# A change to a kernel

A Trainium2 kernel in raw Bass. Each change is traced through the code before it is run; then its result is given, and at the end why.

## The inputs

From the reference program:

~~~python
kernel_name = 'mk_seq_preln_d1_jaxref_r4_7b5705'
_drawn_inputs = setup_inputs
def setup_inputs(seed: int=0):
    np.random.seed(seed)
    _w = jnp.asarray
    def _L0_attn_setup():
        import jax, jax.numpy as jnp
        import numpy as np
        D_MODEL = 512
        N_HEADS = 32
        N_KV_HEADS = 8
        D_K = D_MODEL // N_HEADS
        REPS = N_HEADS // N_KV_HEADS
        B, S = (2, 512)
        key = jax.random.key(seed)
        ks = jax.random.split(key, 6)
        sd = 1.0 / np.sqrt(D_MODEL)
        return {'x': jax.random.normal(ks[0], (B, S, D_MODEL), jnp.float32), 'Wq': jax.random.normal(ks[1], (D_MODEL, N_HEADS * D_K), jnp.float32) * sd, 'bq': jnp.zeros((N_HEADS * D_K,), jnp.float32), 'Wk': jax.random.normal(ks[2], (D_MODEL, N_KV_HEADS * D_K), jnp.float32) * sd, 'bk': jnp.zeros((N_KV_HEADS * D_K,), jnp.float32), 'Wv': jax.random.normal(ks[3], (D_MODEL, N_KV_HEADS * D_K), jnp.float32) * sd, 'bv': jnp.zeros((N_KV_HEADS * D_K,), jnp.float32), 'Wo': jax.random.normal(ks[4], (N_HEADS * D_K, D_MODEL), jnp.float32) * sd, 'bo': jnp.zeros((D_MODEL,), jnp.float32)}
    _L0_attn_in = _L0_attn_setup()
    def _L0_ffn_setup():
        import jax, jax.numpy as jnp
        import numpy as np
        NUM_EXPERTS_PER_TOK = 2
        key = jax.random.key(seed)
        k1, k2, k3, k4 = jax.random.split(key, 4)
        B, S, D, O, E = (4, 512, 512, 512, 8)
        x = jax.random.normal(k1, (B, S, D), dtype=jnp.float32)
        gate_w = jax.random.normal(k2, (E, D), dtype=jnp.float32) * (1.0 / np.sqrt(D))
        expert_w = jax.random.normal(k3, (E, O, D), dtype=jnp.float32) * (1.0 / np.sqrt(D))
        expert_b = jax.random.normal(k4, (E, O), dtype=jnp.float32) * 0.01
        return {'x': x, 'gate_w': gate_w, 'expert_w': expert_w, 'expert_b': expert_b}
    _L0_ffn_in = _L0_ffn_setup()
    _d = {'L0_attn_x': _L0_attn_in['x'], 'L0_attn_Wq': _L0_attn_in['Wq'], 'L0_attn_bq': _L0_attn_in['bq'], 'L0_attn_Wk': _L0_attn_in['Wk'], 'L0_attn_bk': _L0_attn_in['bk'], 'L0_attn_Wv': _L0_attn_in['Wv'], 'L0_attn_bv': _L0_attn_in['bv'], 'L0_attn_Wo': _L0_attn_in['Wo'], 'L0_attn_bo': _L0_attn_in['bo'], 'L0_ffn_gate_w': _L0_ffn_in['gate_w'], 'L0_ffn_expert_w': _L0_ffn_in['expert_w'], 'L0_ffn_expert_b': _L0_ffn_in['expert_b']}
    _x0 = _d['L0_attn_x']
    _d['L0_attn_x'] = jax.random.normal(jax.random.fold_in(jax.random.key(seed), 1), (1, 2048, 512), dtype=_x0.dtype)
    del _x0
    return _d
def setup_inputs(seed=0):
    import zlib
    import numpy as np
    out = dict(_drawn_inputs(seed))
    spreads = {'L0_attn_bq': (0.0, 0.312),
     'L0_attn_bk': (0.0, 0.8),
     'L0_attn_bv': (0.0, 0.1),
     'L0_attn_bo': (0.0, 0.1)}
    factors = {'L0_ffn_expert_b': 8.0}
    for name, (base, spread) in spreads.items():
        noise = np.random.default_rng([zlib.crc32(name.encode()), seed]).standard_normal(out[name].shape)
        drawn = base * np.exp(spread * noise) if base else spread * noise
        out[name] = jnp.asarray(drawn.astype(out[name].dtype))
    for name, factor in factors.items():
        out[name] = (out[name] * factor).astype(out[name].dtype)
    return out
~~~

## The kernel

This version passes the check below. Parts that the changes do not touch are left out, as marked.

~~~python
from contextlib import ExitStack
import concourse.bass as bass
from concourse import mybir
ALU = mybir.AluOpType
ACT = mybir.ActivationFunctionType
AX = mybir.AxisListType
F32 = mybir.dt.float32
BF16 = mybir.dt.bfloat16
U32 = mybir.dt.uint32
F32R = mybir.dt.float32r
P = 128
EPS = 1e-5
def preln_attention_moe(nc, x, Wq, bq, Wk, bk, Wv, bv, Wo, bo, gate_w, expert_w, expert_b, out):
    _, T, D = x.shape
    E = gate_w.shape[1]
    KVD = Wk.shape[1]
    DK = 16
    G = KVD // DK
    REP = D // KVD
    KD = D // P
    CH = 512
    NC = T // CH
    TT = CH // P
    NKT = T // P
    NKC = T // CH
    N = G * NC
    SCALE = DK ** -0.5
    CROW = 3 * DK
    ROWS = CROW + 2
    HALVES = (0, 64)
    NQD = NKD = 3 * len(HALVES)
    PROJ = [(0, 0)] + [(0, u) for u in range(1, 5)] + [(c, 0) for c in range(1, NC)]
    EARLY = len(PROJ)
    PROJ += [(c, u) for c in range(1, NC) for u in range(1, 5)]
    PROJ_BANK = [u if p < EARLY else [0, 1, 6, 7][u - 1] for p, (c, u) in enumerate(PROJ)]
    SLOTS = 4
    KSLOTS = 4
    BEHIND = 2
    SPLIT, MAX_T = 9, 10
    PRING = 16
    UNITS = NKT * REP
    SBANKS = [0, 1, 7]
    RING = [("score", u) for u in range(UNITS)]
# ... lines 44 to 46 left out
    MUNITS = REP * TT * NKC // 2
    AHEAD = MUNITS - 2 * SPLIT
    def maximum_of(i, kt):
        return (i + 1, AHEAD + 2 * kt) if kt < SPLIT else (i + 2, 2 * (kt - SPLIT))
    NS = 2 * T // P + E - 1
    SR = 4
    slots_x = nc.dram_tensor("slots_x", [NS * P, D], F32).ap()
    slots_y = nc.dram_tensor("slots_y", [NS * P, D], F32).ap()
    q_parts = nc.dram_tensor("q_parts", [2, D, T], F32).ap()
    k_parts = nc.dram_tensor("k_parts", [2, KVD, T], F32).ap()
    at_parts = nc.dram_tensor("at_parts", [2, D, T], F32).ap()
    sums_rec = nc.dram_tensor("sums_rec", [REP, CH], F32).ap()
    x_t = x.rearrange("a (n p) d -> p (a n) d", p=P)
    out_t = out.rearrange("a (n p) d -> p (a n) d", p=P)
    with ExitStack() as ctx:
        def sb(name, shape, dt=F32):
            return ctx.enter_context(nc.sbuf_tensor(name, shape, dt))
        def sem(name):
            return ctx.enter_context(nc.semaphore(name))
        bank = ctx.enter_context(nc.psum_tensor("bank", [P, 8, CH], F32))
# ... lines 67 to 70 left out
        bq_sb = sb("bq_sb", [P, KD])
        bk_sb = sb("bk_sb", [P, 1])
        bo_sb = sb("bo_sb", [P, D])
        ones = sb("ones", [P, P])
        before = sb("before", [P, P])
# ... lines 76 to 88 left out
        eps_sb = sb("eps_sb", [P, 1])
        table_warm = sb("table_warm", [P, 2])
# ... lines 91 to 104 left out
        def in_turn(*turns):
            made = []
            for turn in turns:
                with ExitStack() as stack:
                    made.append([stack.enter_context(nc.sbuf_tensor(name, shape, dt)) for name, shape, dt in turn])
            return made
        (xT, parts, qf), = in_turn(
            [("xT", [P, NC, KD, CH], F32), ("parts", [P, 5, 2, CH], F32R), ("qf", [P, 5, CH], F32)])
        with nc.sbuf_tensor("we_raw", [P, E, KD, D], F32) as we_raw:
# ... lines 114 to 138 left out
        (x_all,), (q_st, k_st, arena_p, v_all) = in_turn(
            [("x_all", [P, NKT, D], F32)],
            [("q_st", [P, SLOTS, REP, CH], F32R),
             ("k_st", [P, KSLOTS, T], F32R),
             ("arena_p", [P, 8192], F32),
             ("v_all", [P, NKT, KVD], F32)])
        x2_all = sb("x2_all", [P, NKT, D])
        ORDER = [3, 4, 5, 6, 0, 1, 2, 7]
        EA = 6
# ... lines 148 to 159 left out
        wv_sb = arena_p[:, 6656:7168].rearrange("p (k n) -> p k n", k=KD)
        bv_sb = arena_p[:, 7168:7680].rearrange("p (t n) -> p t n", t=TT)
# ... lines 162 to 165 left out
        wa_dma = sem("wa_dma")
        wo_dma = sem("wo_dma")
        wc_dma = sem("wc_dma")
        consts = sem("consts")
# ... lines 170 to 178 left out
        proj_evac = sem("proj_evac")
        v_full = sem("v_full")
        v_evac = sem("v_evac")
        hi_ready = sem("hi_ready")
        parts_ready = sem("parts_ready")
        parts_stored = sem("parts_stored")
# ... lines 185 to 187 left out
        q_dma = sem("q_dma")
# ... lines 189 to 201 left out
        shift_dma = sem("shift_dma")
        o_ready = sem("o_ready")
# ... lines 204 to 210 left out
        o_lo = sem("o_lo")
# ... lines 212 to 219 left out
        x2_ready = sem("x2_ready")
# ... lines 221 to 260 left out
        def ring_bank(entry):
            return SBANKS[RING.index(entry) % len(SBANKS)]
        B_MAX = ring_bank(("maxima", 0))
        block = ctx.enter_context(nc.Block())
        @block.gpsimd
        def _(pool):
# ... lines 267 to 281 left out
                      allow_small_or_imprecise_dtypes=True).then_inc(pool_step, 1)
            pool.iota(slot_no[:, :, :], [[1, NS], [0, E]], base=0, channel_multiplier=0,
                      allow_small_or_imprecise_dtypes=True).then_inc(pool_step, 1)
            pool.wait_ge(eye_ready, 1)
            pool.affine_select(out=before_tile[:, :, :], in_=before_tile[:, :, :], compare_op=ALU.is_gt, fill=0.0,
                               base=0, pattern=[[E, NKT + 1], [0, E]], channel_multiplier=-1).then_inc(pool_step, 1)
            pool.dma_start(wo_raw[:, :, :], Wo.rearrange("(k p) n -> p k n", p=P)).then_inc(wo_dma, 16)
            pool.wait_ge(pool_step, 10)
            pool.wait_ge(ident_ready, 1)
            for r in HALVES:
                for slot in range(KSLOTS):
                    pool.dma_start(k_st[r + CROW:r + ROWS, slot, :].rearrange("p (r s) -> p r s", s=P).bitcast(F32),
                                   ones[0:2, :].unsqueeze(1).to_broadcast([2, T // P, P])).then_inc(ones_ready, 16)
            pool.memset(rec_b[:, :], 1.0).then_inc(pool_step, 1)
            def place_values(g):
                pool.tensor_copy(v_cur[:, :, 0:DK], v_all[:, :, bass.ds(g * DK, DK)]).then_inc(v_ready, 1)
            for p, (c, u) in enumerate(PROJ):
                if p == EARLY + 4:
                    pool.wait_ge(parts_ready, p)
                    pool.wait_ge(v_evac, NC)
                    place_values(0)
                    pool.wait_ge(v_ready, 1)
                pool.wait_ge(hi_ready, p + 1)
                pool.tensor_tensor(parts[:, u, 1, :], qf[:, u, :], parts[:, u, 0, :].bitcast(F32),
                                   ALU.subtract).then_inc(parts_ready, 1)
            pool.wait_ge(parts_stored, 16 * len(PROJ))
            pool.dma_start(bo_sb[:, :], bo.partition_broadcast(P)).then_inc(wc_dma, 16)
            pool.wait_ge(consts, 6)
            pool.dma_start(wg_sb[:, :, 0:E], gate_w.rearrange("(k p) n -> p k n", p=P)).then_inc(wc_dma, 16)
            pool.wait_ge(proj_full, len(PROJ))
            def load_expert(e):
                pool.dma_start(we_raw[:, bass.ds(e, 1), :, :].squeeze(1),
                               expert_w[bass.ds(e, 1)].squeeze(0).rearrange("(k p) n -> p k n", p=P)).then_inc(wc_dma, 16)
# ... lines 315 to 317 left out
            def divide_outputs(i):
                g, qc = (i - 1) // NC, (i - 1) % NC
                pool.wait_ge(o_ready, i + 1)
                for h in range(REP):
                    row = 32 * h + DK
# ... lines 323 to 342 left out
            def shift_lo(j):
                pool.wait_ge(max_read, j)
                pool.tensor_tensor(shift[:, 1, :], negated, shift[:, 0, :].bitcast(F32), ALU.subtract).then_inc(neg_ready, 1)
            def residual(c):
                pool.wait_ge(s_full, UNITS * (N - NC + c + 1))
                pool.dma_start(x2_all[:, c * TT:(c + 1) * TT, :], x_t[:, c * TT:(c + 1) * TT, :]).then_inc(xr_dma, 16)
            def add_bias_o(c):
                pool.wait_ge(xr_dma, 16 * (c + 1))
                for t in range(TT):
                    tile = x2_all[:, c * TT + t, :]
                    pool.tensor_tensor(tile, tile, bo_sb[:, :], ALU.add).then_inc(xb_ready, 1)
# ... lines 354 to 383 left out
            for b in range(SR):
                pool.wait_ge(ys_dma[b], 16 * (len(range(b, NS, SR)) + 1))
            pool.wait_ge(xt_evac, 2 + NS)
            for n in range(NKT):
# ... lines 388 to 393 left out
        def _(sp):
            for t in range(TT):
                sp.dma_start(x_all[:, t, :], x_t[:, t, :]).then_inc(x0_dma[t], 16)
            for t in range(TT):
                sp.wait_ge(x0_dma[t], 16)
                sp.sem_inc(x_ready, 1)
            sp.wait_ge(wa_dma, 16 * 9)
            for c in range(1, NC):
                sp.dma_start(x_all[:, c * TT:(c + 1) * TT, :], x_t[:, c * TT:(c + 1) * TT, :]).then_inc(x_dma[c], 16)
            for c in range(1, NC):
                sp.wait_ge(x_dma[c], 16)
                sp.sem_inc(x_ready, 1)
            def wait_first(s, value):
                sp.wait_ge(s, value)
                sp.sem_inc(sp_passed, 1)
            def store_parts(p):
                c, u = PROJ[p]
                sp.wait_ge(parts_ready, p + 1)
                dst = k_parts if u == 0 else q_parts[:, (u - 1) * P:u * P, :]
                sp.dma_start(dst[:, :, c * CH:(c + 1) * CH].rearrange("a p s -> p a s"),
                             parts[:, u, :, :].bitcast(F32)).then_inc(parts_stored, 16)
            def load_keys(g, done):
                src = [k_parts[a].rearrange("(g d) s -> g d s", d=DK)[g] for a in range(2)]
                for r in HALVES:
                    for row, a in ((0, 0), (DK, 0), (2 * DK, 1)):
                        sp.dma_start(k_st[r + row:r + row + DK, g % KSLOTS, :].bitcast(F32), src[a]).then_inc(done, 16)
            def load_queries(j):
                g, qc, slot = j // NC, j % NC, j % SLOTS
                src = [q_parts[a].rearrange("(f d) s -> d f s", d=DK)[:, g * REP:(g + 1) * REP, qc * CH:(qc + 1) * CH]
                       for a in range(2)]
                for r in HALVES:
                    for row, a in ((0, 0), (DK, 1), (2 * DK, 0)):
                        sp.dma_start(q_st[r + row:r + row + DK, slot, :, :].bitcast(F32), src[a]).then_inc(q_dma, 16)
                sp.wait_ge(q_dma, 16 * NQD * (j + 1))
            def place_shift(j):
                sp.wait_ge(neg_ready, 1 + j + 1)
                for r in HALVES:
                    for a in range(2):
                        dst = q_st[r + CROW + a:r + CROW + a + 1, j % SLOTS, :, :].bitcast(F32)
                        sp.dma_start(dst.rearrange("o h (t q) -> o (h t) q", t=TT),
                                     shift[:, a, :].bitcast(F32)).then_inc(shift_dma, 16)
                sp.wait_ge(shift_dma, 1 + 64 * (j + 1))
            def load_attention(c):
                sp.wait_ge(o_dma, 16 * REP * (N - NC + c + 1))
                if c == 1:
                    sp.wait_ge(v_ready, G)
                elif c >= 2:
                    sp.wait_ge(wo_full, TT * (c - 1))
                for a in range(2):
                    sp.dma_start(at_hl[c % 2][a][:, :, :].bitcast(F32),
                                 at_parts[a].rearrange("(k p) t -> p k t", p=P)[:, :, c * CH:(c + 1) * CH]).then_inc(at_dma[c % 2], 16)
            for p in range(EARLY):
                store_parts(p)
            sp.wait_ge(parts_stored, 16 * EARLY)
            load_keys(0, k0_dma)
            load_queries(0)
            for c in range(1, NC):
                for p in range(EARLY + 4 * (c - 1), EARLY + 4 * c):
                    store_parts(p)
                if c == NC - 2:
                    place_shift(0)
                sp.wait_ge(parts_stored, 16 * (EARLY + 4 * c))
                load_queries(c)
            for g in range(1, KSLOTS):
# ... lines 458 to 469 left out
            def load_slots(s, b):
                sp.dma_start(xs[:, b, :], slots_x[bass.ds(s * P, P), :]).then_inc(xs_dma[b], 16)
            def store_slots(s, b):
                wait_first(y_evac, SR + s + 1)
                sp.dma_start(slots_y[bass.ds(s * P, P), :], ys[:, b, :]).then_inc(ys_dma[b], 16)
# ... lines 475 to 490 left out
                sp.dma_start(out_t[:, bass.ds(n, 1), :], x2_all[:, bass.ds(n, 1), :]).then_inc(out_dma, 16)
            sp.wait_ge(out_dma, 16 * NKT)
        @block.scalar
        def _(act):
            for s, n in ((t_evac, 2), (p_ready, 3)):
                act.sem_inc(s, n)
            act.wait_ge(x_ready, 2)
            act.dma_start(wk_sb[:, :, :], Wk.rearrange("(k p) n -> p k n", p=P)).then_inc(wa_dma, 16)
            act.dma_start(wq_sb[:, :, :], Wq.rearrange("(k p) n -> p k n", p=P)).then_inc(wa_dma, 16)
            act.dma_start(wv_sb[:, :, :], Wv.rearrange("(k p) n -> p k n", p=P)).then_inc(wa_dma, 16)
            act.dma_start(bq_sb[:, :], bq).then_inc(wa_dma, 16)
            act.dma_start(bk_sb[:, :], bk).then_inc(wa_dma, 16)
            for t in range(TT):
                act.dma_start(bv_sb[:, t, :], bv.partition_broadcast(P)).then_inc(wa_dma, 16)
            act.wait_ge(consts, 1)
            def deviation(c):
                act.wait_ge(mv_ready, c + 1)
                act.activation(std[:, :], mv[:, :, 1], ACT.Sqrt, bias=eps_sb[:, 0:1]).then_inc(std_ready, 1)
            def evacuate_transposes(c):
                for t in range(TT):
                    act.wait_ge(t_full, c * TT + t + 1)
                    act.activation(xT[:, c, :, t * P:(t + 1) * P],
                                   bank[:, 6 + t % 2, :].rearrange("p (k s) -> p k s", k=KD),
                                   ACT.Copy).then_inc(t_evac, 1)
            def evacuate_projection(p):
                u = PROJ[p][1]
                act.wait_ge(proj_full, p + 1)
                bias = bk_sb[:, 0:1] if u == 0 else bq_sb[:, u - 1:u]
                act.activation(qf[:, u, :], bank[:, PROJ_BANK[p], :], ACT.Identity, bias=bias).then_inc(proj_evac, 1)
                act.wait_ge(proj_evac, p + 1)
                act.activation(parts[:, u, 0, :], qf[:, u, :], ACT.Copy).then_inc(hi_ready, 1)
            act.activation(table_warm[:, 0:1], eps_sb[:, :], ACT.Sqrt)
            deviation(0)
            evacuate_transposes(0)
            act.wait_ge(wa_dma, 16 * 9)
            deviation(1)
            for p in range(5):
                evacuate_projection(p)
            for c in range(1, NC):
                evacuate_transposes(c)
                if c < NC - 1:
                    deviation(c + 1)
                act.wait_ge(parts_stored, 16 * (4 + c))
                evacuate_projection(4 + c)
            for p in range(EARLY, len(PROJ)):
                if PROJ[p][1] == 1:
                    act.wait_ge(parts_stored, 16 * p)
                evacuate_projection(p)
                if p == EARLY + 3:
                    act.wait_ge(wo_dma, 16)
                    act.activation(wo_hi[:, :, :], wo_raw[:, :, :], ACT.Copy).then_inc(wo_split, 1)
                    act.activation(table_warm[:, 1:2], eps_sb[:, :], ACT.Exp)
            def copy_outputs(i):
                act.wait_ge(pv_done, PRING // REP + NKT * i)
                act.wait_ge(o_lo, 1 + i)
                act.activation(o_acc[:, :], bank[:, 6, :], ACT.Copy).then_inc(o_ready, 1)
            def negate_maxima(j):
                maxima = bank[0:REP * TT, B_MAX, 0:P]
                act.wait_ge(mT_full, j + 1)
                act.wait_ge(shift_dma, 1 + 64 * j)
                act.activation(shift[:, 0, :], maxima, ACT.Copy, scale=-1.0).then_inc(neg_hi, 1)
                act.wait_ge(neg_hi, j)
                act.activation(negated, maxima, ACT.Copy, scale=-1.0).then_inc(max_read, 1)
            def round_(i, last):
                for u in range(UNITS):
                    if u == REP * (BEHIND - 1) + 3:
                        copy_outputs(i)
                    if u == REP * (MAX_T + 1) and not last:
                        negate_maxima(i + 1)
                    act.wait_ge(s_full, UNITS * i + u + 1)
                    if u % REP == 0:
                        act.wait_ge(pv_done, NKT * i + u // REP + 1)
                    act.activation(probs[:, u % PRING, :], bank[:, ring_bank(("score", u)), :],
                                   ACT.Exp, scale=SCALE).then_inc(p_ready, 1)
            with act.Fori(0, N - 1) as i:
                round_(i, False)
            round_(N - 1, True)
            copy_outputs(N)
            def hi(dst, src):
                return act.activation(dst, src, ACT.Copy)
            def expert_hi(e):
                hi(we_hi[:, e, :, :], we_raw[:, e, :, :]).then_inc(we_split, 1)
            def gate_evac(g):
                act.wait_ge(gt_full, g + 1)
                act.activation(xgT[:, g % 2, :, :], bank[:, g % 2, :].rearrange("p (k s) -> p k s", k=KD),
                               ACT.Copy).then_inc(gt_evac, 1)
            def logits_evac(k):
                act.wait_ge(lg_full, k + 1)
                act.wait_ge(o_lo, 2 + N)
                act.activation(lgT[:, :], bank[:, 6, :], ACT.Copy).then_inc(lgT_ready, 1)
            def deviation2(n):
                act.wait_ge(var_ready, n + 1)
                act.activation(std2[:, n:n + 1], mv2[:, n, 1:2], ACT.Sqrt, bias=eps_sb[:, 0:1]).then_inc(std2_ready, 1)
# ... lines 584 to 599 left out
            def transposed_hi(q, b):
                act.wait_ge(xt_full, q + 1)
                hi(x2T_hi[:, b, :, :], bank[:, 5 + b, :].rearrange("p (k s) -> p k s", k=KD)).then_inc(xt_hi, 1)
            def output_evac(s, b):
                act.wait_ge(y_full, s + 1)
                act.wait_ge(ys_dma[b], 16 * (s // SR) + 16)
                act.activation(ys[:, b, :], bank[:, b, :], ACT.Copy).then_inc(y_evac, 1)
# ... lines 607 to 615 left out
            def slot_step(s, b):
                if not (isinstance(s, int) and s == NS - 1):
                    transposed_hi(s + 1, (b + 1) % 2)
                output_evac(s, b)
# ... lines 620 to 626 left out
        def _(pe):
            pe.wait_ge(ident_ready, 1)
            pe.wait_ge(consts, 7)
            def transpose_chunk(c):
                for t in range(TT):
                    pe.wait_ge(xn_ready, c * TT + t + 1)
                    pe.wait_ge(t_evac, c * TT + t + 1)
                    for k in range(KD):
                        mm = pe.transpose(bank[:, 6 + t % 2, k * P:(k + 1) * P], xn[:, t, k * P:(k + 1) * P], ident[:, :])
                    mm.then_inc(t_full, 1)
            def projection_step(p, k):
                c, u = PROJ[p]
                before_p = [q for q in range(p) if PROJ_BANK[q] == PROJ_BANK[p]]
                if k == 0 and before_p:
                    pe.wait_ge(proj_evac, before_p[-1] + 1)
                w = wk_sb[:, k, :] if u == 0 else wq_sb[:, k, (u - 1) * P:u * P]
                mm = pe.matmul(bank[:, PROJ_BANK[p], :], w, xT[:, c, k, :], start=(k == 0), stop=(k == KD - 1))
                if k == KD - 1:
                    mm.then_inc(proj_full, 1)
            for c in range(NC):
                transpose_chunk(c)
                if c == 0:
                    pe.wait_ge(wa_dma, 16 * 9)
                pe.wait_ge(t_evac, 2 + TT * (c + 1))
                for k in range(KD):
                    projection_step(0 if c == 0 else 4 + c, k)
                if c > 0:
                    pe.wait_ge(v_evac, c)
                for t in range(TT):
                    for k in range(KD):
                        mm = pe.matmul(bank[:, 5, t * KVD:(t + 1) * KVD], xT[:, c, k, t * P:(t + 1) * P],
                                       wv_sb[:, k, :], start=(k == 0), stop=(k == KD - 1))
                mm.then_inc(v_full, 1)
                if c == 0:
                    for p in range(1, 5):
                        for k in range(KD):
                            projection_step(p, k)
            def max_half(j, m, q):
                h, qt, half = m // (2 * TT), m // 2 % TT, m % 2
                if q == 0:
                    pe.wait_ge(m_done, MUNITS * j + m + 1)
                r = HALVES[q]
                return pe.matmul(bank[:, 2 + 2 * (m % 2) + q, :], q_st[r:r + CROW, j % SLOTS, h, qt * P:(qt + 1) * P],
                                 k_st[r:r + CROW, j // NC % KSLOTS, (2 * half + q) * CH:(2 * half + q + 1) * CH],
                                 start=True, stop=True)
            def max_unit(j, m):
                max_half(j, m, 0)
                max_half(j, m, 1).then_inc(m_full, 1)
            def max_transpose(j):
                pe.wait_ge(maxq_ready, j + 1)
                pe.transpose(bank[0:REP * TT, B_MAX, 0:P], max_q[:, :], ident[:, :]).then_inc(mT_full, 1)
            def ring_bank_free(i, entry):
                r = RING.index(entry) - len(SBANKS)
                if RING[r][0] == "none":
                    r -= len(SBANKS)
                kind, u = RING[r]
                if r < 0:
                    pe.wait_ge(p_ready, UNITS * i + u - UNITS + len(SBANKS) + 1)
                elif kind == "score":
                    pe.wait_ge(p_ready, len(SBANKS) + UNITS * i + u + 1)
                else:
                    pe.wait_ge(max_read, min(i, N - 2) + 1)
            def score_unit(i, u):
                kt, h = u // REP, u % REP
                ring_bank_free(i, ("score", u))
                r = HALVES[h % 2]
                pe.matmul(bank[:, ring_bank(("score", u)), :], k_st[r:r + ROWS, i // NC % KSLOTS, kt * P:(kt + 1) * P],
                          q_st[r:r + ROWS, i % SLOTS, h, :], start=True, stop=True).then_inc(s_full, 1)
            def value_product(i, kt, part):
                if part == 0:
                    pe.wait_ge(p_ready, len(SBANKS) + UNITS * i + REP * (kt + 1))
                half = slice(part * CH // 2, (part + 1) * CH // 2)
                for h in range(REP):
                    mm = pe.matmul(bank[32 * h:32 * h + 32, 6, half], v_cur[:, kt, :],
                                   probs[:, (REP * kt + h) % PRING, half],
                                   start=(kt == 0 and part == 0), stop=(kt == NKT - 1 and part == 1),
                                   skip_group_check=True)
                if part == 1:
                    mm.then_inc(pv_done, 1)
            steps = [(p, k) for p in range(EARLY, len(PROJ)) for k in range(KD)]
            ALONE = 14
            for p, k in steps[:ALONE]:
                projection_step(p, k)
            pe.wait_ge(proj_evac, EARLY)
            pe.wait_ge(v_evac, NC)
            pe.wait_ge(k0_dma, 16 * NKD)
            pe.wait_ge(ones_ready, 16 * KSLOTS * len(HALVES))
            pe.wait_ge(q_dma, 16 * NQD)
            rest, units = len(steps) - ALONE, MUNITS + AHEAD
            for n in range(units):
                j, m = divmod(n, MUNITS)
                if n == MUNITS:
                    pe.wait_ge(q_dma, 16 * NQD * 2)
                max_unit(j, m)
                if n == MUNITS + 1:
                    done = [q for q, _ in steps[:ALONE + n * rest // units] if PROJ_BANK[q] == B_MAX]
                    pe.wait_ge(proj_evac, done[-1] + 1)
                    max_transpose(0)
                if (n + 1) * rest // units > n * rest // units:
                    p, k = steps[ALONE + n * rest // units]
                    if n > MUNITS and k == 0 and PROJ_BANK[p] == B_MAX:
                        pe.wait_ge(neg_ready, 1 + 1)
                    projection_step(p, k)
            pe.wait_ge(proj_evac, len(PROJ))
            def attention_step(i, kt):
                j, m = maximum_of(i, kt)
                with_max = j < N
                if kt == 0:
                    pe.wait_ge(shift_dma, 1 + 64 * (i + 1))
                if kt == SPLIT and with_max:
                    pe.wait_ge(q_dma, 16 * NQD * (j + 1))
                    if j == NC:
                        pe.wait_ge(kr_dma, 16 * NKD * (KSLOTS - 1))
                    elif j % NC == 0 and j // NC >= KSLOTS:
                        pe.wait_ge(kr_dma, 16 * NKD * (j // NC))
                def values(part):
                    if kt >= BEHIND:
                        if kt == BEHIND and part == 0:
                            pe.wait_ge(v_ready, i // NC + 1)
                            pe.wait_ge(o_ready, i + 1)
                        value_product(i, kt - BEHIND, part)
                    elif i > 0:
                        value_product(i - 1, NKT + kt - BEHIND, part)
                if with_max:
                    max_unit(j, m)
                score_unit(i, REP * kt)
                score_unit(i, REP * kt + 1)
                values(0)
                if with_max:
                    max_unit(j, m + 1)
                score_unit(i, REP * kt + 2)
                score_unit(i, REP * kt + 3)
                values(1)
                if kt == MAX_T and i < N - 1:
                    ring_bank_free(i, ("maxima", 0))
                    max_transpose(i + 1)
# ... lines 763 to 768 left out
            def product(out_, lhs, rhs, first=True, last=True):
                terms = [(lhs[0], rhs[0]), (lhs[1], rhs[0]), (lhs[0], rhs[1])]
                for q, (a, w) in enumerate(terms):
                    for k in range(KD):
                        mm = pe.matmul(out_, a(k), w(k), start=(q == 0 and k == 0), stop=(q == 2 and k == KD - 1))
                return mm
# ... lines 775 to 777 left out
            def gate_transpose(g):
                pe.wait_ge(xg_ready, g + 1)
                pe.wait_ge(gt_evac, g + 1)
                if g == 0:
                    pe.wait_ge(o_ready, N + 1)
                for k in range(KD):
                    mm = pe.transpose(bank[:, g % 2, k * P:(k + 1) * P], xg[:, g % 2, k * P:(k + 1) * P], ident[:, :])
                mm.then_inc(gt_full, 1)
            def gate_logits(g):
                k, t = g // TT, g % TT
                if t == 0 and k > 0:
                    pe.wait_ge(lgT_ready, k)
                pe.wait_ge(gt_evac, 2 + g + 1)
                for d in range(KD):
                    mm = pe.matmul(bank[32 * d:32 * d + 32, 6, t * P:(t + 1) * P], wg_sb[:, d, :], xgT[:, g % 2, d, :],
                                   start=True, stop=True)
                if t == TT - 1:
                    mm.then_inc(lg_full, 1)
            def logits_back(k):
                pe.wait_ge(lgT_ready, k + 1)
                for t in range(TT):
                    n = k * TT + t
                    mm = pe.matmul(bank[:, 7, n * E:(n + 1) * E], lgT[:, t * P:(t + 1) * P], quarters[:, 0:E],
                                   start=True, stop=True)
                return mm
            def attention_tile(n):
                c, q = n // TT, slice(n % TT * P, (n % TT + 1) * P)
                pe.wait_ge(at_dma[c % 2], 32 * (c // 2 + 1))
                pe.wait_ge(x2_ready, n + 1)
                product(bank[:, 2 + n % 4, :],
                        [lambda k: at_hl[c % 2][0][:, k, q], lambda k: at_hl[c % 2][1][:, k, q]],
                        [lambda k: wo_hi[:, k, :], lambda k: wo_lo[:, k, :]]).then_inc(wo_full, 1)
# ... lines 810 to 821 left out
            def transpose_x(q, b, src):
                pe.wait_ge(xt_evac, q + 1)
                for k in range(KD):
                    mm = pe.transpose(bank[:, 5 + b, k * P:(k + 1) * P], src[:, k * P:(k + 1) * P], ident[:, :])
                mm.then_inc(xt_full, 1)
            def halves(b):
                return [lambda k: x2T_hi[:, b, k, :], lambda k: x2T_lo[:, b, k, :]]
# ... lines 829 to 844 left out
            def transpose_slots(s, b):
                pe.wait_ge(xs_dma[b], 16 * (s // SR) + 16)
                transpose_x(s, b % 2, xs[:, b, :])
            def slot_step(s, b):
                expert = pe.value_load(expert_i[0:1, bass.ds(s, 1)], min_val=0, max_val=E - 1)
                if not (isinstance(s, int) and s == NS - 1):
                    transpose_slots(s + 1, (b + 1) % SR)
                pe.wait_ge(xt_evac, 2 + s + 1)
                pe.wait_ge(y_evac, s + 1)
                product(bank[:, b, :], halves(b % 2),
                        [lambda k: we_hi[:, bass.ds(expert, 1), k, :].squeeze(1),
                         lambda k: we_lo[:, bass.ds(expert, 1), k, :].squeeze(1)]).then_inc(y_full, 1)
# ... lines 857 to 862 left out
                    slot_step(m * SR + b, b)
            for s in range(NS // SR * SR, NS):
                slot_step(s, s % SR)
        @block.vector
        def _(dve):
            for s, n in ((pv_done, PRING // REP), (m_done, 2), (neg_ready, 1),
                         (shift_dma, 1), (o_lo, 2), (x2_ready, 4),
                         (gt_evac, 2), (xt_evac, 2), (bias_done, 2), (y_evac, SR), (sum2, SR),
                         *((ys_dma[b], 16) for b in range(SR))):
                dve.sem_inc(s, n)
            dve.memset(eps_sb[:, :], EPS).then_inc(consts, 1)
            dve.memset(v_cur[:, :, DK:2 * DK], 1.0).then_inc(consts, 1)
            dve.memset(g_pad[:, :, :], 0.0).then_inc(consts, 1)
            dve.memset(be_sb[:, :], 0.0).then_inc(consts, 1)
            dve.memset(wg_sb[:, :, :], 0.0).then_inc(consts, 1)
            dve.wait_ge(ident_ready, 1)
            dve.reduce_sum(gates[:, 0, :], ident[:, :].rearrange("p (n e) -> p e n", e=E), AX.X).then_inc(consts, 1)
            dve.reduce_sum(quarters, ident[:, :].rearrange("p (k e) -> p e k", e=32), AX.X).then_inc(consts, 1)
            dve.wait_ge(consts, 6)
            dve.tensor_copy(before_tile[:, :, :], gates[:, 0:1, :].to_broadcast([P, NKT + 1, E])).then_inc(eye_ready, 1)
            def chain(s, base):
                n = [0]
                def link(ins):
                    n[0] += 1
                    ins.then_inc(s, 1)
                    dve.wait_ge(s, base + n[0])
                    dve.sem_inc(dve_passed, 1)
                return link
            STEPS_N = TT * 2 + 1
            def normalise_chunk(c):
                link = chain(step_n, STEPS_N * c)
                for t in range(TT):
                    dve.wait_ge(x_ready, t + 1 if c == 0 else TT + c)
                    link(dve.bn_stats(stats[:, t, :], x_all[:, bass.ds(c * TT + t, 1), :].squeeze(1)))
                for t in range(TT):
                    link(dve.bn_aggr(mv[:, t, :], stats[:, t, :]))
                dve.sem_inc(mv_ready, 1)
                dve.wait_ge(std_ready, c + 1)
                link(dve.reciprocal(rstd[:, :], std[:, :]))
                if c > 0:
                    dve.wait_ge(t_full, TT * c)
                for t in range(TT):
                    dve.tensor_scalar(xn[:, t, :], x_all[:, bass.ds(c * TT + t, 1), :].squeeze(1), mv[:, t, 0:1],
                                      rstd[:, t:t + 1], ALU.subtract, ALU.mult).then_inc(xn_ready, 1)
            def evacuate_values(c):
                dve.wait_ge(v_full, c + 1)
                dve.tensor_tensor(v_all[:, c * TT:(c + 1) * TT, :], bank[:, 5, :].rearrange("p (t n) -> p t n", t=TT),
                                  bv_sb[:, :, :], ALU.add).then_inc(v_evac, 1)
            normalise_chunk(0)
            for c in range(1, NC):
                normalise_chunk(c)
                evacuate_values(c - 1)
            evacuate_values(NC - 1)
            def reduce_unit(j, m):
                dve.wait_ge(m_full, MUNITS * j + m + 1)
                dve.reduce_max(max_kc[:, m:m + 1], bank[:, 2 + 2 * (m % 2):4 + 2 * (m % 2), :].rearrange("p a s -> p (a s)"),
                               AX.X).then_inc(m_done, 1)
            def combine_max(j):
                dve.wait_ge(m_done, 2 + MUNITS * (j + 1))
                dve.reduce_max(max_q[:, :], max_kc[:, :].rearrange("p (r c) -> p r c", c=2),
                               AX.X).then_inc(maxq_ready, 1)
            def make_shift(j, part):
                maxima = bank[0:REP * TT, B_MAX, 0:P]
                if part == 0:
                    dve.wait_ge(mT_full, j + 1)
                    dve.tensor_scalar(shift[:, 0, :], maxima, -1.0, None, ALU.mult).then_inc(step_m, 1)
                else:
                    dve.wait_ge(step_m, j + 1)
                    dve.scalar_tensor_tensor(shift[:, 1, :], maxima, -1.0, shift[:, 0, :].bitcast(F32),
                                             ALU.mult, ALU.subtract).then_inc(neg_ready, 1)
# ... lines 933 to 940 left out
            def reciprocal_sums(i):
                dve.wait_ge(sums_dma, 16 * REP * i)
                dve.reciprocal(sums[:, :], sums[:, :]).then_inc(rec_ready, 1)
            def round_(i):
                def i_is(n):
                    return isinstance(i, int) and i == n
                last = i_is(N - 1)
                for kt in range(NKT):
                    for half in range(2):
                        j, m = maximum_of(i, kt)
                        if not isinstance(i, int) or j < N:
                            reduce_unit(j, m + half)
                        if kt == 5 and half == 0 and not i_is(0):
                            reciprocal_sums(i)
                    if kt == SPLIT and last:
                        dve.wait_ge(wo_split, 1)
                        dve.tensor_tensor(wo_lo[:, :, :], wo_raw[:, :, :], wo_hi[:, :, :],
                                          ALU.subtract).then_inc(wlo_ready, 1)
                    if kt == SPLIT - 1 and not last:
                        combine_max(i + 1)
                        dve.wait_ge(maxq_ready, i + 2)
# ... lines 962 to 966 left out
            def expert_lo(o):
                e = ORDER[o]
                dve.wait_ge(we_split, o + 1)
                dve.tensor_tensor(we_lo[:, e, :, :], we_raw[:, e, :, :], we_hi[:, e, :, :].bitcast(F32),
                                  ALU.subtract).then_inc(elo_ready, 1)
            def residual_add(n):
                tile = x2_all[:, n, :]
                dve.wait_ge(wo_full, n + 1)
                dve.wait_ge(xb_ready, n + 1)
                dve.tensor_tensor(tile, bank[:, 2 + n % 4, :], tile, ALU.add).then_inc(x2_ready, 1)
            def statistics(n):
                dve.wait_ge(x2_ready, 4 + n + 1)
                dve.sem_inc(dve_passed, 1)
                if n >= 2:
                    dve.wait_ge(var_ready, n - 1)
                    dve.sem_inc(dve_passed, 1)
                dve.bn_stats(stats2[:, n % 2, :], x2_all[:, n, :]).then_inc(stats_ready, 1)
            def variance(n):
                dve.wait_ge(stats_ready, n + 1)
                dve.sem_inc(dve_passed, 1)
                dve.bn_aggr(mv2[:, n, :], stats2[:, n % 2, :]).then_inc(var_ready, 1)
            def gate_tile(g):
                dve.wait_ge(std2_ready, g + 1)
                dve.reciprocal(rstd2[:, g:g + 1], std2[:, g:g + 1]).then_inc(rstd_ready, 1)
                dve.wait_ge(rstd_ready, g + 1)
                dve.sem_inc(dve_passed, 1)
                dve.wait_ge(gt_evac, g + 1)
                dve.sem_inc(dve_passed, 1)
                dve.tensor_scalar(xg[:, g % 2, :], x2_all[:, g, :], mv2[:, g, 0:1], rstd2[:, g:g + 1],
                                  ALU.subtract, ALU.mult).then_inc(xg_ready, 1)
# ... lines 997 to 1011 left out
            def normalise_tile(n, b):
                dve.tensor_scalar(xn2[:, b, :], x2_all[:, bass.ds(n, 1), :].squeeze(1),
                                  mv2[:, bass.ds(n, 1), 0], rstd2[:, bass.ds(n, 1)],
                                  ALU.subtract, ALU.mult).then_inc(xn2_ready, 1)
            def transposed_lo(q, b):
                dve.wait_ge(xt_hi, q + 1)
                dve.tensor_tensor(x2T_lo[:, b, :, :], bank[:, 5 + b, :].rearrange("p (k s) -> p k s", k=KD),
                                  x2T_hi[:, b, :, :], ALU.subtract).then_inc(xt_evac, 1)
# ... lines 1020 to 1026 left out
            def choose(src, a, mask):
                link(dve.reduce_max(top[:, 2 * a, :, :].squeeze(2), src[:, :, :], AX.X))
                link(dve.tensor_tensor(pick[:, :, :], src[:, :, :], top[:, 2 * a, :, :].to_broadcast(tok), ALU.is_equal))
                link(dve.tensor_tensor(pick[:, :, :], pick[:, :, :], rev[:, :, :], ALU.mult))
                link(dve.reduce_max(top[:, 2 * a + 1, :, :].squeeze(2), pick[:, :, :], AX.X))
                link(dve.tensor_tensor(mask[:, :, :], rev[:, :, :], top[:, 2 * a + 1, :, :].to_broadcast(tok),
                                       ALU.is_equal))
# ... lines 1034 to 1068 left out
            def gate_columns(n, b):
                dve.tensor_copy(g_pad[:, b, 0:E], gates[:, bass.ds(n, 1), :].squeeze(1)).then_inc(gw_ready, 1)
            def add_bias(n, b):
                tile = x2_all[:, bass.ds(n, 1), :].squeeze(1)
                dve.wait_ge(bias_full, n + 1)
                dve.tensor_tensor(tile, bank[:, b, :], tile, ALU.add).then_inc(bias_done, 1)
# ... lines 1075 to 1098 left out
_INS = ["L0_attn_x", "L0_attn_Wq", "L0_attn_bq", "L0_attn_Wk", "L0_attn_bk", "L0_attn_Wv", "L0_attn_bv",
        "L0_attn_Wo", "L0_attn_bo", "L0_ffn_gate_w", "L0_ffn_expert_w", "L0_ffn_expert_b"]
def kernel(**inputs):
# ... lines 1102 to 1106 left out
    for name in _INS:
# ... lines 1108 to 1116 left out
        args.append(nc.dram_tensor(f"in_{name}", a.shape, mybir.dt.from_np(a.dtype), kind="ExternalInput").ap())
    out = nc.dram_tensor("out_y", arrays["in_L0_attn_x"].shape, F32, kind="ExternalOutput").ap()
# ... lines 1119 to 1122 left out
~~~

## The check

Each version is built for the chip and then run in the instruction-level simulator with its race detector on. The run must end, and the outputs must be finite and agree with the reference within bounds. A version can fail by a data race, a semaphore race, a deadlock, NaN or inf, wrong values, a read of memory that it has not written, or a refusal by the build. The simulator fills memory that was never written with NaN and refuses most reads of bytes that still belong to an earlier tile.

## Change 1, to the kernel above

~~~diff
--- before.py
+++ after.py
@@ -31,7 +31,8 @@
     NQD = NKD = 3 * len(HALVES)
     PROJ = [(0, 0)] + [(0, u) for u in range(1, 5)] + [(c, 0) for c in range(1, NC)]
     EARLY = len(PROJ)
-    PROJ += [(c, u) for c in range(1, NC) for u in range(1, 5)]
+    PROJ += [(c, u) for c in range(1, NC) for u in (1, 2, 4, 3)]
+    LAST = len(PROJ) - 1
     PROJ_BANK = [u if p < EARLY else [0, 1, 6, 7][u - 1] for p, (c, u) in enumerate(PROJ)]
     SLOTS = 4
     KSLOTS = 4
@@ -285,7 +286,6 @@
             pool.wait_ge(eye_ready, 1)
             pool.affine_select(out=before_tile[:, :, :], in_=before_tile[:, :, :], compare_op=ALU.is_gt, fill=0.0,
                                base=0, pattern=[[E, NKT + 1], [0, E]], channel_multiplier=-1).then_inc(pool_step, 1)
-            pool.dma_start(wo_raw[:, :, :], Wo.rearrange("(k p) n -> p k n", p=P)).then_inc(wo_dma, 16)
             pool.wait_ge(pool_step, 10)
             pool.wait_ge(ident_ready, 1)
             for r in HALVES:
@@ -301,6 +301,8 @@
                     pool.wait_ge(v_evac, NC)
                     place_values(0)
                     pool.wait_ge(v_ready, 1)
+                if p == EARLY - 1:
+                    pool.dma_start(wo_raw[:, :, :], Wo.rearrange("(k p) n -> p k n", p=P)).then_inc(wo_dma, 16)
                 pool.wait_ge(hi_ready, p + 1)
                 pool.tensor_tensor(parts[:, u, 1, :], qf[:, u, :], parts[:, u, 0, :].bitcast(F32),
                                    ALU.subtract).then_inc(parts_ready, 1)
@@ -397,6 +399,10 @@
             for t in range(TT):
                 sp.wait_ge(x0_dma[t], 16)
                 sp.sem_inc(x_ready, 1)
+            sp.dma_start(bk_sb[:, :], bk).then_inc(wa_dma, 16)
+            sp.dma_start(bq_sb[:, :], bq).then_inc(wa_dma, 16)
+            for t in range(TT):
+                sp.dma_start(bv_sb[:, t, :], bv.partition_broadcast(P)).then_inc(wa_dma, 16)
             sp.wait_ge(wa_dma, 16 * 9)
             for c in range(1, NC):
                 sp.dma_start(x_all[:, c * TT:(c + 1) * TT, :], x_t[:, c * TT:(c + 1) * TT, :]).then_inc(x_dma[c], 16)
@@ -424,7 +430,8 @@
                 for r in HALVES:
                     for row, a in ((0, 0), (DK, 1), (2 * DK, 0)):
                         sp.dma_start(q_st[r + row:r + row + DK, slot, :, :].bitcast(F32), src[a]).then_inc(q_dma, 16)
-                sp.wait_ge(q_dma, 16 * NQD * (j + 1))
+                if j > 0:
+                    sp.wait_ge(q_dma, 16 * NQD * (j + 1))
             def place_shift(j):
                 sp.wait_ge(neg_ready, 1 + j + 1)
                 for r in HALVES:
@@ -442,11 +449,15 @@
                 for a in range(2):
                     sp.dma_start(at_hl[c % 2][a][:, :, :].bitcast(F32),
                                  at_parts[a].rearrange("(k p) t -> p k t", p=P)[:, :, c * CH:(c + 1) * CH]).then_inc(at_dma[c % 2], 16)
-            for p in range(EARLY):
+            for p in range(5):
+                store_parts(p)
+            sp.wait_ge(parts_stored, 16 * 5)
+            load_queries(0)
+            for p in range(5, EARLY):
                 store_parts(p)
             sp.wait_ge(parts_stored, 16 * EARLY)
             load_keys(0, k0_dma)
-            load_queries(0)
+            sp.wait_ge(q_dma, 16 * NQD)
             for c in range(1, NC):
                 for p in range(EARLY + 4 * (c - 1), EARLY + 4 * c):
                     store_parts(p)
@@ -494,15 +505,12 @@
         def _(act):
             for s, n in ((t_evac, 2), (p_ready, 3)):
                 act.sem_inc(s, n)
+            act.wait_ge(consts, 1)
+            act.activation(table_warm[:, 0:1], eps_sb[:, :], ACT.Sqrt)
             act.wait_ge(x_ready, 2)
             act.dma_start(wk_sb[:, :, :], Wk.rearrange("(k p) n -> p k n", p=P)).then_inc(wa_dma, 16)
             act.dma_start(wq_sb[:, :, :], Wq.rearrange("(k p) n -> p k n", p=P)).then_inc(wa_dma, 16)
             act.dma_start(wv_sb[:, :, :], Wv.rearrange("(k p) n -> p k n", p=P)).then_inc(wa_dma, 16)
-            act.dma_start(bq_sb[:, :], bq).then_inc(wa_dma, 16)
-            act.dma_start(bk_sb[:, :], bk).then_inc(wa_dma, 16)
-            for t in range(TT):
-                act.dma_start(bv_sb[:, t, :], bv.partition_broadcast(P)).then_inc(wa_dma, 16)
-            act.wait_ge(consts, 1)
             def deviation(c):
                 act.wait_ge(mv_ready, c + 1)
                 act.activation(std[:, :], mv[:, :, 1], ACT.Sqrt, bias=eps_sb[:, 0:1]).then_inc(std_ready, 1)
@@ -519,7 +527,6 @@
                 act.activation(qf[:, u, :], bank[:, PROJ_BANK[p], :], ACT.Identity, bias=bias).then_inc(proj_evac, 1)
                 act.wait_ge(proj_evac, p + 1)
                 act.activation(parts[:, u, 0, :], qf[:, u, :], ACT.Copy).then_inc(hi_ready, 1)
-            act.activation(table_warm[:, 0:1], eps_sb[:, :], ACT.Sqrt)
             deviation(0)
             evacuate_transposes(0)
             act.wait_ge(wa_dma, 16 * 9)
@@ -532,7 +539,7 @@
                     deviation(c + 1)
                 act.wait_ge(parts_stored, 16 * (4 + c))
                 evacuate_projection(4 + c)
-            for p in range(EARLY, len(PROJ)):
+            for p in range(EARLY, LAST):
                 if PROJ[p][1] == 1:
                     act.wait_ge(parts_stored, 16 * p)
                 evacuate_projection(p)
@@ -552,8 +559,11 @@
                 act.wait_ge(neg_hi, j)
                 act.activation(negated, maxima, ACT.Copy, scale=-1.0).then_inc(max_read, 1)
             def round_(i, last):
+                first = isinstance(i, int) and i == 0
                 for u in range(UNITS):
-                    if u == REP * (BEHIND - 1) + 3:
+                    if first and u == REP + 2:
+                        evacuate_projection(LAST)
+                    if not first and u == REP * (BEHIND - 1) + 3:
                         copy_outputs(i)
                     if u == REP * (MAX_T + 1) and not last:
                         negate_maxima(i + 1)
@@ -562,7 +572,8 @@
                         act.wait_ge(pv_done, NKT * i + u // REP + 1)
                     act.activation(probs[:, u % PRING, :], bank[:, ring_bank(("score", u)), :],
                                    ACT.Exp, scale=SCALE).then_inc(p_ready, 1)
-            with act.Fori(0, N - 1) as i:
+            round_(0, False)
+            with act.Fori(1, N - 1) as i:
                 round_(i, False)
             round_(N - 1, True)
             copy_outputs(N)
@@ -650,17 +661,19 @@
                 pe.wait_ge(t_evac, 2 + TT * (c + 1))
                 for k in range(KD):
                     projection_step(0 if c == 0 else 4 + c, k)
-                if c > 0:
-                    pe.wait_ge(v_evac, c)
-                for t in range(TT):
-                    for k in range(KD):
-                        mm = pe.matmul(bank[:, 5, t * KVD:(t + 1) * KVD], xT[:, c, k, t * P:(t + 1) * P],
-                                       wv_sb[:, k, :], start=(k == 0), stop=(k == KD - 1))
-                mm.then_inc(v_full, 1)
                 if c == 0:
                     for p in range(1, 5):
                         for k in range(KD):
                             projection_step(p, k)
+            pe.wait_ge(proj_evac, 5)
+            for c in range(NC):
+                if c > 1:
+                    pe.wait_ge(v_evac, c - 1)
+                for t in range(TT):
+                    for k in range(KD):
+                        mm = pe.matmul(bank[:, 4 + c % 2, t * KVD:(t + 1) * KVD], xT[:, c, k, t * P:(t + 1) * P],
+                                       wv_sb[:, k, :], start=(k == 0), stop=(k == KD - 1))
+                mm.then_inc(v_full, 1)
             def max_half(j, m, q):
                 h, qt, half = m // (2 * TT), m // 2 % TT, m % 2
                 if q == 0:
@@ -703,8 +716,8 @@
                                    skip_group_check=True)
                 if part == 1:
                     mm.then_inc(pv_done, 1)
-            steps = [(p, k) for p in range(EARLY, len(PROJ)) for k in range(KD)]
-            ALONE = 14
+            steps = [(p, k) for p in range(EARLY, LAST) for k in range(KD)]
+            ALONE = 2
             for p, k in steps[:ALONE]:
                 projection_step(p, k)
             pe.wait_ge(proj_evac, EARLY)
@@ -727,7 +740,7 @@
                     if n > MUNITS and k == 0 and PROJ_BANK[p] == B_MAX:
                         pe.wait_ge(neg_ready, 1 + 1)
                     projection_step(p, k)
-            pe.wait_ge(proj_evac, len(PROJ))
+            pe.wait_ge(proj_evac, LAST)
             def attention_step(i, kt):
                 j, m = maximum_of(i, kt)
                 with_max = j < N
@@ -743,10 +756,16 @@
                     if kt >= BEHIND:
                         if kt == BEHIND and part == 0:
                             pe.wait_ge(v_ready, i // NC + 1)
+                            pe.wait_ge(proj_evac, len(PROJ))
                             pe.wait_ge(o_ready, i + 1)
                         value_product(i, kt - BEHIND, part)
                     elif i > 0:
                         value_product(i - 1, NKT + kt - BEHIND, part)
+                    elif kt == 0:
+                        projection_step(LAST, part)
+                    elif part == 0:
+                        projection_step(LAST, 2)
+                        projection_step(LAST, 3)
                 if with_max:
                     max_unit(j, m)
                 score_unit(i, REP * kt)
@@ -866,7 +885,7 @@
         @block.vector
         def _(dve):
             for s, n in ((pv_done, PRING // REP), (m_done, 2), (neg_ready, 1),
-                         (shift_dma, 1), (o_lo, 2), (x2_ready, 4),
+                         (shift_dma, 1), (o_lo, 2), (o_ready, 1), (x2_ready, 4),
                          (gt_evac, 2), (xt_evac, 2), (bias_done, 2), (y_evac, SR), (sum2, SR),
                          *((ys_dma[b], 16) for b in range(SR))):
                 dve.sem_inc(s, n)
@@ -906,13 +925,13 @@
                                       rstd[:, t:t + 1], ALU.subtract, ALU.mult).then_inc(xn_ready, 1)
             def evacuate_values(c):
                 dve.wait_ge(v_full, c + 1)
-                dve.tensor_tensor(v_all[:, c * TT:(c + 1) * TT, :], bank[:, 5, :].rearrange("p (t n) -> p t n", t=TT),
+                dve.tensor_tensor(v_all[:, c * TT:(c + 1) * TT, :], bank[:, 4 + c % 2, :].rearrange("p (t n) -> p t n", t=TT),
                                   bv_sb[:, :, :], ALU.add).then_inc(v_evac, 1)
             normalise_chunk(0)
             for c in range(1, NC):
                 normalise_chunk(c)
-                evacuate_values(c - 1)
-            evacuate_values(NC - 1)
+            for c in range(NC):
+                evacuate_values(c)
             def reduce_unit(j, m):
                 dve.wait_ge(m_full, MUNITS * j + m + 1)
                 dve.reduce_max(max_kc[:, m:m + 1], bank[:, 2 + 2 * (m % 2):4 + 2 * (m % 2), :].rearrange("p a s -> p (a s)"),
~~~

### Trace

1. The diff in order, with T=2048, so NC=4, TT=4, NKT=16, KD=4 and EARLY=8.
 - PROJ: late order becomes u = 1, 2, 4, 3; `LAST` = 19.
 - Pool: the `wo_raw` load moves to just before the work for p=7.
 - SP: issues six bias loads on `wa_dma`; loads queries 0 after five stores; its `q_dma` wait moves later.
 - ACT: the Sqrt warm-up moves earlier; bias loads leave; projection 19 moves into round 0 at u=6; `copy_outputs(0)` goes; round 0 is peeled.
 - PE: value projections follow all chunks and alternate banks 4 and 5; ALONE is 2; projection 19 (bank 6) goes into attention steps 0 and 1.
 - DVE: presets `o_ready` to 1 and evacuates values after all normalisation, from banks 4 and 5.

2. Late banks are p=8/12/16 bank 0, 9/13/17 bank 1, 10/14/18 bank 7, 11/15/19 bank 6. PE, ACT, Pool and SP all index PROJ, so weights, bias, slot and DRAM rows follow u together. Projection 19 is `(3, 3)`. Its k=0 wait is `before_p[-1] + 1` = 16, the evacuation of p=15 from bank 6.

3. Bias loads: ACT issues 3 and SP 6, a total of 9·16 = 144, the value every `wa_dma` waiter asks for. No partial count is used, so different completion orders cannot satisfy a wait early. SP issues its six before its own wait, which rules out a cycle. The earlier Sqrt waits `consts` 1, whose first increment is the `eps_sb` memset.

4. Does the early query load damage `x_all`? `x_all` and `q_st` begin at the same bytes. Slot 0 is 4·512·4 = 8 KiB, exactly tiles 0..3. SP waits `parts_stored` 80, behind projections 0..4, which read xT chunk 0, whose transposes waited for `xn_ready` 1..4. Every DVE read of those tiles has ended. Stores 1..4 hold all query rows of chunk 0. SP later waits `q_dma` 96 before load 1, so the load batches do not mix on that semaphore; PE also waits 96.

5. Value projections: `pe.wait_ge(proj_evac, 5)` frees bank 4, last used by p=4. Chunk 0 uses bank 4, chunk 1 bank 5, chunk 2 waits `v_evac` 1 and chunk 3 waits 2. DVE reads `4 + c % 2` likewise. The four column groups in a bank run one after another; the Trainium skill's PSUM page says a start clears bits, not data, so finished columns keep their sums. PE waits `v_evac` 4 before maxima units use banks 2..5. xT is kept for all chunks, and `v_all` lies after 96 KiB of its allocation, outside the 32 KiB of `x_all`.

6. Removed waits on DVE: chunk c still waits `t_full` 4c before overwriting `xn`, `x_ready` before reading x, and `std_ready` before the reciprocal. ACT overwrites `std` for chunk 2 only after transposes of chunk 1, hence after that reciprocal. DVE no longer waits for v_full between chunks, and PE needs no `v_evac` until all transposes are done. No cycle.

7. Interleaving: MUNITS=32, AHEAD=14, units=46; steps = 11·4 = 44, rest = 42. At n=33, 33·42//46 = 30, so 32 steps (p=8..15) are finished. The maxima transpose thus meets no half-built group in any ring bank, and waits for the last evacuation of B_MAX. Later use of that bank waits `neg_ready` 2, after the maxima are read. At n=45, 46·42//46 = 42: all 44 steps are issued. PE then waits `proj_evac` 19, freeing banks 0, 1 and 7 for scores.

8. Does projection 19 deadlock round 0? PE needs `shift_dma` 65; SP's `place_shift(0)` runs in its c=2 trip, before it waits for part 19. PE issues scores 0, 1, step 0, scores 2, 3, step 1, scores 4, 5, then steps 2 and 3. Score 5 needs p_ready 6, three exponentials. ACT finishes u=0..5, waits proj_full 20, evacuates, then continues. PE's next barrier, `proj_evac` 20 at kt=2, follows score 9, which needs the exponential of u=6; ACT has passed the evacuation by then. SP loads queries 2 before its c=3 trip, so `q_dma` 288 at kt=9 is reachable. Round 1's shift comes after store 19 and load 3. This closes without a cycle.

9. Data of projection 19: slot 3 of `qf` and `parts` last held p=15. ACT's wait `parts_stored` 256 at p=16 covers its store and Pool's read. Expert loads over xT and parts wait both `parts_stored` 320 and `proj_full` 20. Bank 6 is first taken by `value_product(0, 0)` after `proj_evac` 20.

10. Can probabilities overwrite `wq_sb` while projection 19 reads it? Before u=6, ACT may write probs slots 0..5, floats 0..3071 if probs starts at arena offset 0. The shown view puts `wv_sb` at 6656. The placement of `wq_sb` and probs is left out, so nothing is concluded. Slots from 6 on are written after proj_full 20.

11. `o_ready`: removing copy 0 loses one increment and the DVE preset supplies it. PE round 0 needs 1; copy 1 makes 2, which round 1 and `divide_outputs(1)` require; the gate waits N+1, after copy N. ACT's first increment is ordered after round 0, so the wait for 1 is met only by the preset. Copy 1 waits o_lo 2, the preset. `divide_outputs` is partly left out, but its printed indexing starts at i=1. ACT rounds are 0, 1..N-2, N-1, none missing; counts of p_ready, neg_hi and max_read are unchanged.

12. `wo_raw`: Pool issues the load before `hi_ready` 8, and ACT waits `wo_dma` 16 at p=11. A later load has its reader still guarded.

13. No printed line gives a fault. The riskiest new access is projection 19 in bank 6 beside value products, closed by `pe.wait_ge(proj_evac, len(PROJ))`; the unseen arena placement in step 10 leaves some doubt. The forecast is that the version passes.

Verdict before the run: it passes the check (chance of passing: 83 in 100).

### Result

The version passed the check. It also gave the right result on a Trainium2 chip.

## Why change 1 passed

A near version deadlocked:

~~~text
DeadlockException: Deadlock detected!
simulate(): machine quiescent with 54 timeline(s) still parked — deadlock:
  core 0 I-14727: parked on SemWait { wait: SyncWait { sync_type: semaphore, id: 133, ant_name: Some("p_ready"), wait_mode: sem_ge_imm, wait_value: Some(1924), wait_reg: None }, receive_overhead_ns: 29 }
  core 0 I-16790: parked on SemWait { wait: SyncWait { sync_type: semaphore, id: 136, ant_name: Some("m_full"), wait_mode: sem_ge_imm, wait_value: Some(1009), wait_reg: None }, receive_overhead_ns: 7 }
[cut]
~~~

From that version to this one:

~~~diff
--- before.py
+++ after.py
@@ -574,5 +574,5 @@
                                    ACT.Exp, scale=SCALE).then_inc(p_ready, 1)
             round_(0, False)
-            with act.Fori(1, N - 2) as i:
+            with act.Fori(1, N - 1) as i:
                 round_(i, False)
             round_(N - 1, True)
~~~

The change peels round 0 off the ACT loop, so the three pieces must still give every round 0 to N-1 exactly once. They do: `round_(0, False)`, `act.Fori(1, N - 1)`, whose end is exclusive, and `round_(N - 1, True)`.

With N = 32 and UNITS = 64, the near version's `Fori(1, N - 2)` covers rounds 1 to 29 and skips round 30. After round 29, `p_ready` stands at 3 + 30·64 = 1923. PE's `score_unit(30, 3)` reuses the bank of score 0 and waits for 3 + 64·30 + 0 + 1 = 1924, the printed value. ACT has gone on to round 31, whose first exponential waits for `s_full` 1985, which PE cannot reach.

DVE's wait for `m_full` 1009 is 32·31 + 16 + 1, the maxima unit (31, 16) that PE issues at kt = 1 of round 30. PE is parked in kt = 0. The printed waits give no line, so these sites are likely, but both numbers fit. The deciding rule, that each engine must run the same set of rounds, comes from the code's semaphore counts.

The deferred projection is kept safe by `pe.wait_ge(proj_evac, len(PROJ))` before the first value product takes bank 6. The `o_ready` preset replaces the dropped copy 0.

The trace in hindsight. The forecast was right. Step 11 decided it with "ACT rounds are 0, 1..N-2, N-1, none missing", the property the near version loses, together with the `o_ready` count. Steps 7 to 9 close the deferred projection: 32 steps done at n = 33, all 44 at n = 45, `q_dma` 288, and evacuation of projection 19 at u = 6. Step 10 rested on the left-out placement of `wq_sb` and probs and rightly concluded nothing; the pass shows the race detector reported nothing there, without printing the layout. The `divide_outputs` part of step 11 also leaned on a partly left-out body.

To carry over. When a round is peeled off a loop on one engine, list the rounds from the peeled call, the loop bounds and the tail call, and check that the semaphore total after each piece meets the other engines' next wait.
